# A change to a kernel

A Trainium2 kernel in Tile for eight cores. Each change is traced through the code before it is run; then its result is given, and at the end why.

## The inputs

From the reference program:

~~~python
kernel_name = 'mk_conv_preact_d2_conv_nchw384_25aa02'
def setup_float32(seed: int = 0):
    np.random.seed(seed)
    _w = jnp.asarray
    def _rec_inputs():
        import jax
        import jax.numpy as jnp
        _gk = jax.random.key(0)
        x = -0.0001538 + 1 * jax.random.normal(jax.random.fold_in(_gk, 1), (4, 384, 64, 64), jnp.float32)
        return x
    x = _rec_inputs()
    def _L0_conv_setup():
        import jax, jax.numpy as jnp
        import numpy as np
        DIM = 384
        D_STATE = 16
        D_CONV = 4
        EXPAND = 2
        D_INNER = EXPAND * DIM
        DT_RANK = DIM // 16
        B_SZ, H_SP, W_SP = (4, 64, 64)
        def _silu(v):
            return v * jax.nn.sigmoid(v)
        key = jax.random.key(0)
        ks = jax.random.split(key, 12)
        s = lambda k, shape, scale: jax.random.normal(k, shape, dtype=jnp.float32) * scale
        x = jax.random.normal(ks[0], (B_SZ, DIM, H_SP, W_SP), dtype=jnp.float32)
        inputs = {'x': x, 'ln_w': jnp.ones((DIM,), jnp.float32), 'ln_b': jnp.zeros((DIM,), jnp.float32), 'in_proj_w': s(ks[1], (2 * D_INNER, DIM), DIM ** (-0.5)), 'conv_w': s(ks[2], (D_INNER, 1, D_CONV), D_CONV ** (-0.5)), 'conv_b': s(ks[3], (D_INNER,), 0.02), 'x_proj_w': s(ks[4], (DT_RANK + 2 * D_STATE, D_INNER), D_INNER ** (-0.5)), 'dt_w': s(ks[5], (D_INNER, DT_RANK), DT_RANK ** (-0.5)), 'dt_b': s(ks[6], (D_INNER,), 0.5) - 4.0, 'A_log': jnp.log(jnp.broadcast_to(jnp.arange(1, D_STATE + 1, dtype=jnp.float32), (D_INNER, D_STATE))), 'D': jnp.ones((D_INNER,), jnp.float32), 'out_proj_w': s(ks[7], (DIM, D_INNER), D_INNER ** (-0.5))}
        return inputs
    _L0_conv_all = _L0_conv_setup()
    _L0_conv_in = {k: v for k, v in _L0_conv_all.items() if k in ('ln_w', 'ln_b', 'in_proj_w', 'conv_w', 'conv_b', 'x_proj_w', 'dt_w', 'dt_b', 'A_log', 'D', 'out_proj_w', )}
    del _L0_conv_all
    def _L1_conv_setup():
        import jax, jax.numpy as jnp
        import numpy as np
        K, P, S, HEADS = (3, 1, 2, 12)
        key = jax.random.key(0)
        ks = jax.random.split(key, 6)
        B, C, H, W = (8, 384, 64, 64)
        k4h = K ** 4 * HEADS
        return {'x': jax.random.normal(ks[0], (B, C, H, W), jnp.float32), 'attn_w': jax.random.normal(ks[1], (k4h, C), jnp.float32) * 0.02, 'attn_b': jnp.zeros((k4h,), jnp.float32), 'conv_w': jax.random.normal(ks[2], (K * K * C, C), jnp.float32) * np.sqrt(2.0 / (K * K * C)), 'proj_w': jax.random.normal(ks[3], (C, C), jnp.float32) * 0.02, 'proj_b': jnp.zeros((C,), jnp.float32)}
    _L1_conv_all = _L1_conv_setup()
    _L1_conv_in = {k: v for k, v in _L1_conv_all.items() if k in ('attn_w', 'attn_b', 'conv_w', 'proj_w', 'proj_b', )}
    del _L1_conv_all
    return {
        "x": x,
        "L0_conv_ln_w": _L0_conv_in["ln_w"],
        "L0_conv_ln_b": _L0_conv_in["ln_b"],
        "L0_conv_in_proj_w": _L0_conv_in["in_proj_w"],
        "L0_conv_conv_w": _L0_conv_in["conv_w"],
        "L0_conv_conv_b": _L0_conv_in["conv_b"],
        "L0_conv_x_proj_w": _L0_conv_in["x_proj_w"],
        "L0_conv_dt_w": _L0_conv_in["dt_w"],
        "L0_conv_dt_b": _L0_conv_in["dt_b"],
        "L0_conv_A_log": _L0_conv_in["A_log"],
        "L0_conv_D": _L0_conv_in["D"],
        "L0_conv_out_proj_w": _L0_conv_in["out_proj_w"],
        "L1_conv_attn_w": _L1_conv_in["attn_w"],
        "L1_conv_attn_b": _L1_conv_in["attn_b"],
        "L1_conv_conv_w": _L1_conv_in["conv_w"],
        "L1_conv_proj_w": _L1_conv_in["proj_w"],
        "L1_conv_proj_b": _L1_conv_in["proj_b"],
    }
def setup_inputs():
    return {k: jnp.asarray(v).astype(jnp.bfloat16) for k, v in setup_float32(0).items()}
~~~

## The kernel

This version passes the check below. Parts that the changes do not touch are left out, as marked.

~~~python
import numpy as np
import concourse.bass as bass
from concourse import mybir
from concourse.kernels.custom_comms import collective
BF = mybir.dt.bfloat16
F32 = mybir.dt.float32
ALU = mybir.AluOpType
ACT = mybir.ActivationFunctionType
AX = mybir.AxisListType
ET = mybir.EngineType
T = 512
NCH = 8
NS = 16
HEADS = 12
PAIRS = [[0, 1], [2, 3], [4, 5], [6, 7]]
def input_shard_spec():
    return {
        "x": (("core_a", "core_b"), None, None, None),
        "L0_conv_dt_w": ("hbm", None),
        "L0_conv_dt_b": ("hbm",),
        "L0_conv_A_log": ("hbm", None),
        "L0_conv_D": ("hbm",),
        "L0_conv_out_proj_w": (None, "hbm"),
    }
def _bf16(a):
    import ml_dtypes
    return np.asarray(a, dtype=np.float32).astype(ml_dtypes.bfloat16)
def kernel(tc, ins, outs):
# ... lines 29 to 31 left out
    V, S, G, PE = nc.vector, nc.scalar, nc.gpsimd, nc.tensor
    pid = sync.partition_id()
    hb = pid % 2
# ... lines 35 to 45 left out
    P_d = [nc.dram_tensor(f"part{k}", [384, T], BF, kind="Internal") for k in range(NCH)]
    R_d = [nc.dram_tensor(f"red{k}", [384, T], BF, kind="Internal") for k in range(NCH)]
    C_d = [nc.dram_tensor(f"cst{k}", [NS, T], BF, kind="Internal") for k in range(NCH)]
    attnT_d = nc.dram_tensor("attnT_d", [128, 3, 972], BF, kind="Internal")
    convT_d = nc.dram_tensor("convT_d", [9, 128, 3, 384], BF, kind="Internal")
    projT_d = nc.dram_tensor("projT_d", [128, 3, 384], BF, kind="Internal")
    X1_d = nc.dram_tensor("x1pad", [384, 68 * 64], BF, kind="Internal")
    with tc.sbuf_pool(name="keep", bufs=1) as keep:
        ident = keep.tile([128, 128], BF, name="ident")
        sync.dma_start(out=ident[:], in_=ident_d[:, :])
        flags = keep.tile([128, 4], F32, name="flags")
        sync.dma_start(out=flags[:], in_=flag_d[bass.ds(hb, 1), :, :].rearrange("a p f -> p (a f)"))
        ones_col = keep.tile([128, 1], BF, name="ones_col")
        V.memset(ones_col[:], 1.0)
        ones_row = keep.tile([1, 128], BF, name="ones_row")
        V.memset(ones_row[:], 1.0)
        onesm = keep.tile([128, 128], BF, name="onesm")
        V.memset(onesm[:], 1.0)
        epsc = keep.tile([128, 1], F32, name="epsc")
        V.memset(epsc[:], 1e-5)
        st2 = keep.tile([128, 3, NCH, 6], F32, name="st2")
        def gn_coeffs(pool, psum, mv, tag):
            gmask = pool.tile([128, 3, 384], F32, name=f"gmask_{tag}")
            sync.dma_start(out=gmask[:], in_=gmask_d[:, :, :].rearrange("t p c -> p t c"))
            e = pool.tile([128, 3, 2], F32, name=f"e_{tag}")
            sq = pool.tile([128, 3], F32, name=f"sq_{tag}")
            V.tensor_tensor(sq[:], mv[:, :, 0], mv[:, :, 0], ALU.mult)
            V.tensor_copy(e[:, :, 0], mv[:, :, 0])
            V.tensor_tensor(e[:, :, 1], mv[:, :, 1], sq[:], ALU.add)
            gp = psum.tile([128, 512], F32, name="m")
            for ct in range(3):
                for kt in range(3):
                    PE.matmul(gp[:, 2 * ct:2 * ct + 2], gmask[:, kt, 128 * ct:128 * ct + 128], e[:, kt, :],
                              start=(kt == 0), stop=(kt == 2))
            g = pool.tile([128, 3, 2], F32, name=f"g_{tag}")
            V.tensor_scalar(g[:].rearrange("p a b -> p (a b)"), gp[:, 0:6], 1.0 / 12.0, None, ALU.mult)
            var = pool.tile([128, 3], F32, name=f"var_{tag}")
            V.tensor_tensor(sq[:], g[:, :, 0], g[:, :, 0], ALU.mult)
            V.tensor_tensor(var[:], g[:, :, 1], sq[:], ALU.subtract)
            V.tensor_scalar(var[:], var[:], 0.0, None, ALU.max)
            std = pool.tile([128, 3], F32, name=f"std_{tag}")
            S.activation(std[:], var[:], ACT.Sqrt, bias=epsc[:])
            s = pool.tile([128, 3], F32, name=f"s_{tag}")
            V.reciprocal(s[:], std[:])
            b = pool.tile([128, 3], F32, name=f"b_{tag}")
            V.tensor_tensor(b[:], g[:, :, 0], s[:], ALU.mult)
            V.tensor_scalar(b[:], b[:], -1.0, None, ALU.mult)
            return s, b
        with tc.sbuf_pool(name="mw", bufs=1) as mw:
            inT = mw.tile([128, 3, 1152], BF, name="inT")
            wb = mw.tile([128, 9], F32, name="wb")
            xpT = mw.tile([128, 6, 56], BF, name="xpT")
            dtT = mw.tile([24, 384], BF, name="dtT")
            outT = mw.tile([128, 3, 384], BF, name="outT")
            cdiag = mw.tile([128, 6, 4, 128], BF, name="cdiag")
            convb = mw.tile([128, 6], F32, name="convb")
            dtb = mw.tile([128, 3], F32, name="dtb")
            aneg = mw.tile([128, 3, NS], F32, name="aneg")
            ddiag = mw.tile([128, 3, 128], BF, name="ddiag")
            fident = mw.tile([128, 128], BF, name="fident")
            sb1 = mw.tile([128, 6], F32, name="sb1")
            rstd = mw.tile([128, 32], BF, name="rstd")
            maskI = mw.tile([128, 128, 4], BF, name="maskI")
            V.tensor_copy(maskI[:], ident[:].unsqueeze(2).to_broadcast([128, 128, 4]))
            V.tensor_scalar(fident[:], ident[:], flags[:, 0:1], None, ALU.mult)
            with tc.sbuf_pool(name="pw", bufs=1) as pw, tc.psum_pool(name="pps", bufs=4) as pps:
                lnw = pw.tile([128, 3], BF, name="lnw")
                sync.dma_start(out=lnw[:], in_=ins["L0_conv_ln_w"].rearrange("(t p) -> p t", p=128))
                lnb = pw.tile([128, 3], BF, name="lnb")
                sync.dma_start(out=lnb[:], in_=ins["L0_conv_ln_b"].rearrange("(t p) -> p t", p=128))
                lnw32 = pw.tile([128, 3], F32, name="lnw32")
                V.tensor_copy(lnw32[:], lnw[:])
                wn = pw.tile([128, 9, 384], BF, name="wn")
                W = ins["L0_conv_in_proj_w"]
# ... lines 120 to 122 left out
                xpn = pw.tile([56, 2, 384], BF, name="xpn")
                for i, off in enumerate((hb * 384, (1 - hb) * 384)):
                    sync.dma_start(out=xpn[:, i, :], in_=ins["L0_conv_x_proj_w"][:, bass.ds(off, 384)])
                cwn = pw.tile([128, 6, 4], BF, name="cwn")
                cbn = pw.tile([128, 6], BF, name="cbn")
# ... lines 128 to 132 left out
                dtn = pw.tile([128, 3, 24], BF, name="dtn")
                sync.dma_start(out=dtn[:], in_=ins["L0_conv_dt_w"].rearrange("(t p) r -> p t r", p=128))
                dtbn = pw.tile([128, 3], BF, name="dtbn")
                sync.dma_start(out=dtbn[:], in_=ins["L0_conv_dt_b"].rearrange("(t p) -> p t", p=128))
                aln = pw.tile([128, 3, NS], BF, name="aln")
                sync.dma_start(out=aln[:], in_=ins["L0_conv_A_log"].rearrange("(t p) n -> p t n", p=128))
                dn = pw.tile([128, 3], BF, name="dn")
                sync.dma_start(out=dn[:], in_=ins["L0_conv_D"].rearrange("(t p) -> p t", p=128))
                on = pw.tile([128, 3, 384], BF, name="on")
                sync.dma_start(out=on[:], in_=ins["L0_conv_out_proj_w"].rearrange("(t p) d -> p t d", p=128))
                g_all = pw.tile([128, 3, 4096], BF, name="g_all")
# ... lines 144 to 147 left out
                st1 = pw.tile([128, 3, 8, 6], F32, name="st1")
                mv1 = pw.tile([128, 3, 2], F32, name="mv1")
# ... lines 150 to 156 left out
                gsq = pw.tile([128, 3, 4096], BF, name="gsq")
# ... lines 158 to 165 left out
                lnp = pps.tile([128, 512], F32, name="m")
# ... lines 167 to 172 left out
                mu = pw.tile([128, 64], F32, name="mu")
                V.tensor_scalar(mu[:], lnp[:, 0:64], 1.0 / 384.0, None, ALU.mult)
                mu2 = pw.tile([128, 32], F32, name="mu2")
# ... lines 176 to 178 left out
                sd = pw.tile([128, 32], F32, name="sd")
# ... lines 180 to 182 left out
                wT = pw.tile([128, 3, 1152], BF, name="wT")
                wS = pw.tile([128, 3, 1152], BF, name="wS")
                for ct in range(3):
                    for a, b in ((0, 5), (5, 9)):
                        tp = pps.tile([128, 1024], BF, name="m")
# ... lines 188 to 191 left out
                wbp = pps.tile([128, 512], F32, name="m")
# ... lines 193 to 197 left out
                for e0 in range(0, 1152, 384):
                    cm = pps.tile([128, 512], F32, name="m")
# ... lines 200 to 204 left out
                tp = pps.tile([128, 1024], BF, name="m")
# ... lines 206 to 208 left out
                tp = pps.tile([128, 1024], BF, name="m")
# ... lines 210 to 212 left out
                for j in range(3):
                    tp = pps.tile([128, 1024], BF, name="m")
# ... lines 215 to 217 left out
                cw32 = pw.tile([128, 6, 4], F32, name="cw32")
# ... lines 219 to 221 left out
                d32 = pw.tile([128, 3], F32, name="d32")
# ... lines 223 to 236 left out
            ):
                state = {}
                hs = [[mw.tile([128, T], BF, name=f"h{j}_{n}") for n in range(NS)] for j in range(3)]
                xbprev = {}
                def l1_weights():
                    aw = ins["L1_conv_attn_w"].rearrange("(hp q) c -> q hp c", q=9)
                    for q in range(9):
                        t = ma.tile([128, 384], BF, name="wload")
                        sync.dma_start(out=t[0:108, :], in_=aw[q])
                        tp = psm.tile([128, 1024], BF, name="m")
                        for ct in range(3):
                            PE.transpose(tp[:, 128 * ct:128 * ct + 108], t[0:108, 128 * ct:128 * ct + 128], ident[0:108, 0:108])
                        w = ma.tile([128, 3, 128], BF, name="wst")
# ... lines 250 to 252 left out
                    for k in range(9):
                        for ot in range(3):
                            t = ma.tile([128, 384], BF, name="wload")
                            r0 = 384 * k + 128 * ot
                            sync.dma_start(out=t[:], in_=ins["L1_conv_conv_w"][r0:r0 + 128, :])
                            tp = psm.tile([128, 1024], BF, name="m")
                            for ct in range(3):
                                PE.transpose(tp[:, 128 * ct:128 * ct + 128], t[:, 128 * ct:128 * ct + 128], ident[:])
                            w = ma.tile([128, 3, 128], BF, name="wst")
# ... lines 262 to 264 left out
                    for ot in range(3):
                        t = ma.tile([128, 384], BF, name="wload")
                        sync.dma_start(out=t[:], in_=ins["L1_conv_proj_w"][128 * ot:128 * ot + 128, :])
                        tp = psm.tile([128, 1024], BF, name="m")
                        for ct in range(3):
                            PE.transpose(tp[:, 128 * ct:128 * ct + 128], t[:, 128 * ct:128 * ct + 128], ident[:])
                        w = ma.tile([128, 3, 128], BF, name="wst")
# ... lines 272 to 274 left out
                def phase_a(k):
# ... lines 276 to 278 left out
                    rp = psm.tile([128, 512], F32, name="m")
# ... lines 280 to 283 left out
                    rb = ma.tile([128, T], BF, name="rb")
                    S.copy(rb[:], rp[:])
                    xo = ma.tile([128, 3, T], BF, name="xo")
                    sync.dma_start(out=xo[:], in_=xin[:, :, t0:t0 + T].rearrange("t p f -> p t f"))
                    d["xo"] = xo
                    xr = ma.tile([128, 3, T], BF, name="xr", bufs=1)
# ... lines 290 to 294 left out
                    for i in range(6):
                        p = psm.tile([128, 512], F32, name="m")
                        for ct in range(3):
                            PE.matmul(p[:], inT[:, ct, 128 * i:128 * i + 128], xr[:, ct, :], start=(ct == 0), stop=(ct == 2))
                        xt = ma.tile([128, T], BF, name=f"xb{i}")
# ... lines 300 to 304 left out
                    for i in range(6):
                        p = psm.tile([128, 512], F32, name="m")
# ... lines 307 to 315 left out
                        xct = ma.tile([128, T], BF, name=f"xc{i}", bufs=2 if i < 3 else 1)
# ... lines 317 to 322 left out
                    for j in range(3):
                        p = psm.tile([128, 512], F32, name="m")
                        for ct in range(3):
                            PE.matmul(p[:], inT[:, ct, 768 + 128 * j:896 + 128 * j], xr[:, ct, :], start=(ct == 0), stop=(ct == 2))
                        zt = ma.tile([128, T], BF, name=f"sz{j}")
# ... lines 328 to 330 left out
                    p = psm.tile([128, 512], F32, name="m")
                    for i in range(6):
                        PE.matmul(p[0:56, :], xpT[:, i, :], xc[i][:], start=(i == 0), stop=(i == 5))
                    xd = ma.tile([56, T], BF, name="xd")
# ... lines 335 to 337 left out
                    for h in range(4):
                        cb = ma.tile([128, 4, T], BF, name="cb", bufs=6)
                        sync.dma_start(out=cb[:], in_=C_d[k][4 * h:4 * h + 4, :].unsqueeze(0).to_broadcast([128, 4, T]))
                        d["cb"].append(cb)
                    bp = psm.tile([128, 1024], BF, name="m")
                    for tb in range(4):
                        PE.transpose(bp[:, 64 * tb:64 * tb + 56], xd[:, 128 * tb:128 * tb + 128], ident[0:56, 0:56])
                    bt = ma.tile([128, 4, NS], BF, name="bt")
                    V.tensor_copy(bt[:], bp[:, 0:256].rearrange("p (a b) -> p a b", b=64)[:, :, 24:40])
                    d["D"] = []
                    for h in range(4):
                        row = []
                        for tb in range(4):
                            dg = ma.tile([128, 128, 4], BF, name=f"dg{tb}", bufs=6)
# ... lines 352 to 357 left out
                    for j in range(3):
                        p = psm.tile([128, 512], F32, name="m")
                        PE.matmul(p[:], dtT[:, 128 * j:128 * j + 128], xd[0:24, :], start=True, stop=True)
                        dtt = ma.tile([128, T], BF, name=f"dt{j}")
                        S.activation(dtt[:], p[:], ACT.Softplus, bias=dtb[:, j:j + 1])
                        d["dt"].append(dtt)
                        u = ma.tile([128, T], BF, name=f"u{j}", bufs=1)
# ... lines 365 to 367 left out
                    uT = ma.tile([128, 4, 384], BF, name="uT")
                    for tb in range(0, 4, 2):
                        tp = psm.tile([128, 1024], BF, name="m")
# ... lines 371 to 377 left out
                def scans(k):
                    d = state[k]
                    yg, yps = [], []
                    for j in range(3):
                        yp = psy.tile([128, 512], F32, name=f"y{j}")
                        PE.matmul(yp[:], ddiag[:, j, :], d["xc"][j][:], start=True, stop=False)
                        yps.append(yp)
                    for n in range(NS):
                        for j in range(3):
                            a = ms.tile([128, T], F32, name="a", bufs=6)
                            S.activation(a[:], d["dt"][j][:], ACT.Exp, scale=aneg[:, j, n:n + 1])
                            bp = psb.tile([128, 512], F32, name="b")
# ... lines 390 to 394 left out
                            hc = ms.tile([128, T], BF, name="hc", bufs=4)
# ... lines 396 to 398 left out
                    for j in range(3):
                        g = ms.tile([128, T], BF, name=f"yg{j}", bufs=1)
# ... lines 401 to 403 left out
                    po = ms.tile([128, 3, T], BF, name="po", bufs=1)
                    for ct in range(3):
                        p = psm.tile([128, 512], F32, name="m")
# ... lines 407 to 412 left out
                    xs = ms.tile([128, 3, T], BF, name="xs", bufs=1)
# ... lines 414 to 418 left out
                zt = keep.tile([128, 3, 192], BF, name="zt")
# ... lines 420 to 423 left out
                with tc.manual_schedule(engines={ET.Activation}):
# ... lines 425 to 427 left out
                    for k in range(NCH):
                        pa = phase_a(k + 1) if k + 1 < NCH else iter(())
                        for i, _ in enumerate(scans(k)):
                            if i % 4 == 3 and i >= 3:
                                next(pa, None)
                            if i % 8 == 5 and k >= 1:
                                next(lw, None)
                        for _ in pa:
                            pass
                    for _ in lw:
                        pass
        with (
            tc.sbuf_pool(name="l1", bufs=1) as l1,
        ):
            projT = l1.tile([128, 3, 384], BF, name="projT")
            xf = l1.tile([128, 3, 35, 64], BF, name="xf")
            o_all = l1.tile([128, 3, 9, 544], BF, name="o_all")
            fin = l1.tile([128, 4, 3, 512], BF, name="fin")
            projb = l1.tile([128, 3], BF, name="projb")
            projb32 = l1.tile([128, 3], F32, name="projb32")
            with tc.sbuf_pool(name="la", bufs=1) as la, tc.sbuf_pool(name="lw", bufs=2) as lwk:
                attnT = la.tile([128, 3, 972], BF, name="attnT")
                sync.dma_start(out=attnT[:], in_=attnT_d[:, :, :])
                convT = la.tile([128, 3, 9, 384], BF, name="convT")
                for k in range(9):
                    sync.dma_start(out=convT[:, :, k, :], in_=convT_d[k])
                sync.dma_start(out=projT[:], in_=projT_d[:, :, :])
                ab = la.tile([1, 972], BF, name="abload")
                sync.dma_start(out=ab[:], in_=ins["L1_conv_attn_b"].rearrange("(o f) -> o f", o=1))
                attnb = la.tile([1, 972], BF, name="attnb")
                V.tensor_copy(attnb[:].rearrange("o (q h) -> o q h", q=9), ab[:].rearrange("o (h q) -> o q h", q=9))
                sync.dma_start(out=projb[:], in_=ins["L1_conv_proj_b"].rearrange("(t p) -> p t", p=128))
                V.tensor_copy(projb32[:], projb[:])
                mv2 = l1.tile([128, 3, 2], F32, name="mv2")
                for ct in range(3):
                    V.bn_aggr(mv2[:, ct, :], st2[:, ct, :, :].rearrange("p a b -> p (a b)"))
                sync.dma_start(out=xf[:].rearrange("p t r w -> p t (r w)"),
                               in_=X1_d.rearrange("(t p) f -> p t f", p=128)[:, :, bass.ds(hb * 2048, 35 * 64)])
                xn = la.tile([128, 3, 35, 66], BF, name="xn")
                G.memset(xn[:], 0.0)
                bd = [la.tile([128, 9, 14, 108], BF, name=f"bd{i}") for i in range(1)]
                for t in bd:
                    G.memset(t[:], 0.0)
                vg = la.tile([128, 39, 384], BF, name="vg")
                pooled = la.tile([128, 3, 17, 32], BF, name="pooled")
                with tc.psum_pool(name="lps0", bufs=2) as lps0:
                    s2, b2 = gn_coeffs(l1, lps0, mv2, "l1")
                for ct in range(3):
                    V.tensor_scalar(xn[:, ct, :, 1:65], xf[:, ct, :, :], s2[:, ct:ct + 1], b2[:, ct:ct + 1], ALU.mult, ALU.add)
                V.tensor_scalar(xn[:, :, 0, :], xn[:, :, 0, :], flags[:, 1:2], None, ALU.mult)
                for ct in range(3):
                    t1 = lwk.tile([128, 17, 64], BF, name="t1")
                    V.tensor_tensor(t1[:], xn[:, ct, 1:34:2, 1:65], xn[:, ct, 2:35:2, 1:65], ALU.add)
                    V.tensor_tensor(pooled[:, ct, :, :], t1[:, :, 0:64:2], t1[:, :, 1:64:2], ALU.add)
                pf = pooled[:].rearrange("p t r w -> p t (r w)")
                with (
                    tc.psum_pool(name="psl", bufs=1) as psl,
                    tc.psum_pool(name="psv", bufs=2) as psv,
                    tc.psum_pool(name="pso", bufs=2) as pso,
                ):
                    scale = float(32 ** -0.5)
                    def vconv(r0, nr):
                        m = 32 * nr
                        vt = lwk.tile([128, 9, 384], BF, name="vt")
                        for q in range(9):
                            ki, kj = q // 3, q % 3
                            p = psv.tile([128, 512], F32, name="v")
                            for ct in range(3):
                                for r in range(nr):
                                    PE.matmul(p[32 * r:32 * r + 32, 0:384], xn[:, ct, 2 * (r0 + r) + ki, kj:kj + 63:2],
                                              convT[:, ct, q, :], start=(ct == 0), stop=(ct == 2),
                                              tile_position=(0, 32 * r), skip_group_check=True)
                            if q % 2:
                                V.tensor_copy(vt[0:m, q, :], p[0:m, 0:384])
                            else:
                                S.copy(vt[0:m, q, :], p[0:m, 0:384])
                        pos0 = 32 * r0
                        pos = pos0
                        while pos < pos0 + m:
                            g = pos // 14
                            e = min(14 * g + 14, pos0 + m)
                            i0 = pos - 14 * g
                            sync.dma_start(out=vg[9 * i0:9 * i0 + 9 * (e - pos), g, :], in_=vt[pos - pos0:e - pos0, :, :])
                            pos = e
                    def attn(tl):
                        p0 = 126 * tl
                        m = min(126, 544 - p0)
                        lg = psl.tile([128, 1024], F32, name="lg")
                        for a, b in ((0, 512), (512, 972)):
                            for ct in range(3):
                                PE.matmul(lg[0:m, a:b], pf[:, ct, p0:p0 + m], attnT[:, ct, a:b], start=(ct == 0), stop=False)
                            PE.matmul(lg[0:m, a:b], ones_row[:, 0:m], attnb[:, a:b], start=False, stop=True)
                        mx = lwk.tile([128, 108], F32, name="mx")
                        V.tensor_reduce(mx[0:m, :], lg[0:m, 0:972].rearrange("p (q h) -> p h q", q=9), axis=AX.X, op=ALU.max)
                        sb = lwk.tile([128, 9, 108], F32, name="sb")
                        V.tensor_tensor(sb[0:m], lg[0:m, 0:972].rearrange("p (q h) -> p q h", q=9),
                                        mx[0:m, :].unsqueeze(1).to_broadcast([m, 9, 108]), ALU.subtract)
                        ex = lwk.tile([128, 9, 108], BF, name="ex")
                        S.activation(ex[0:m], sb[0:m], ACT.Exp, scale=scale)
                        sm = lwk.tile([128, 108], F32, name="sm")
                        V.tensor_reduce(sm[0:m, :], ex[0:m].rearrange("p q h -> p h q"), axis=AX.X, op=ALU.add)
                        rc = lwk.tile([128, 108], F32, name="rc")
                        V.reciprocal(rc[0:m, :], sm[0:m, :])
                        if tl == 4:
                            V.tensor_scalar(rc[0:m, :], rc[0:m, :], flags[0:m, 2:3], None, ALU.mult)
                        rcb = lwk.tile([128, 108], BF, name="rcb")
                        V.tensor_copy(rcb[0:m, :], rc[0:m, :])
                        at = lwk.tile([128, 9, 108], BF, name="at")
                        V.tensor_tensor(at[0:m], ex[0:m], rcb[0:m, :].unsqueeze(1).to_broadcast([m, 9, 108]), ALU.mult)
                        ng = (m + 13) // 14
                        for i in range(14):
                            cnt = len(range(i, m, 14))
                            if not cnt:
                                continue
                            for gg in range(cnt):
                                sync.dma_start(out=bd[0][9 * i:9 * i + 9, gg, i, :],
                                               in_=at[i + 14 * gg:i + 14 * gg + 1, :, :])
                        for gg in range(ng):
                            g = 9 * tl + gg
                            np_ = min(14, m - 14 * gg)
                            op = pso.tile([128, 3, 128], F32, name="o")
                            for h in range(HEADS):
                                hr = 32 * (h % 4)
                                PE.matmul(op[hr:hr + 32, h // 4, 0:9 * np_], vg[0:9 * np_, g, 32 * h:32 * h + 32],
                                          bd[0][0:9 * np_, gg, 0:np_, 9 * h:9 * h + 9], start=True, stop=True,
                                          tile_position=(0, hr), skip_group_check=True)
                            src = op[:, :, 0:9 * np_].rearrange("c t (i p) -> c t p i", p=9)
                            dst = o_all[:, :, :, 14 * g:14 * g + np_]
                            S.copy(dst, src)
                    vconv(0, 4)
                    for tl in range(5):
                        if tl < 4:
                            vconv(4 * tl + 4, 4 if tl < 3 else 1)
                        attn(tl)
            with tc.sbuf_pool(name="lg", bufs=1) as lgp, tc.psum_pool(name="psq", bufs=2) as psq:
                gat = lgp.tile([128, 4, 8, 3, 512], BF, name="gat", bufs=1)
                for rb in range(4):
                    m0 = 4 * rb
                    for ot in range(3):
                        p = psq.tile([128, 8, 64], F32, name="q")
                        mms = []
                        for ki in (1, 2, 0):
                            for kj in (1, 2, 0):
                                for ct in range(3):
                                    ms_ = m0 + (1 if ki == 0 else 0)
# ... lines 573 to 576 left out
                                    elif kj == 2:
                                        dst = p[:, ra:8:2, 1:64:2]
                                    else:
                                        rhs = rhs[:, :, 1:32]
                                        dst = p[:, ra:8:2, 1:62:2]
                                    mms.append((dst, projT[:, ct, 128 * ot:128 * ot + 128], rhs))
                        for n_, (o_, l_, r_) in enumerate(mms):
                            PE.matmul(o_, l_, r_, start=(n_ == 0), stop=(n_ == len(mms) - 1), skip_group_check=True)
                        V.scalar_tensor_tensor(fin[:, rb, ot, :], p[:].rearrange("p r w -> p (r w)"), projb32[:, ot:ot + 1],
                                               xf[:, ot, 1 + 8 * rb:9 + 8 * rb, :].rearrange("p r w -> p (r w)"),
                                               ALU.add, ALU.add)
                with tc.collective(replica_groups=[list(range(8))], shared_outs=[gat[:]], sems=4) as cc:
                    for rb in range(4):
                        inc = cc.remote_dma_broadcast_einops(
                            gat[:, rb].rearrange("p r t f -> p r (t f)"),
                            fin[:, rb].rearrange("p t f -> p (t f)"),
                            remote_sem=cc.sems[rb], repeat="R p f -> S p R f")
                        cc.wait_inc(cc.sems[rb], inc, acquire=[gat[:, rb]])
                for rb in range(4):
                    for b in range(4):
                        for hh in range(2):
                            r0 = 32 * hh + 8 * rb
                            sync.dma_start(
                                out=out[b, :, r0:r0 + 8, :].rearrange("(t p) h w -> p t (h w)", p=128),
                                in_=gat[:, rb, 2 * b + hh, :, :])
~~~

## The check

Each version is built for the chip and then run in the instruction-level simulator with its race detector on. The run must end, and the outputs must be finite and agree with the reference within bounds. A version can fail by a data race, a semaphore race, a deadlock, NaN or inf, wrong values, a read of memory that it has not written, or a refusal by the build. The simulator fills memory that was never written with NaN and refuses most reads of bytes that still belong to an earlier tile. Tile gives a tile its slot at its first write; tiles of one tag take their slots in the order in which the code first writes them, while other ready work may be reordered; a deadlock over slots is found when the kernel is built.

## Change 1, to the kernel above

~~~diff
--- before.py
+++ after.py
@@ -49,6 +49,13 @@
     attnT_d = nc.dram_tensor("attnT_d", [128, 3, 972], BF, kind="Internal")
     convT_d = nc.dram_tensor("convT_d", [9, 128, 3, 384], BF, kind="Internal")
     projT_d = nc.dram_tensor("projT_d", [128, 3, 384], BF, kind="Internal")
+    im = np.zeros((128, 14), np.float32)
+    for i in range(14):
+        im[9 * i:9 * i + 9, i] = 1.0
+    imask_d = nc.inline_tensor(im, name="imaskc")
+    v_d = [nc.dram_tensor(f"v{t}_d", [128, 9, 384], BF, kind="Internal") for t in range(5)]
+    at_d = [nc.dram_tensor(f"at{t}_d", [128, 9, 108], BF, kind="Internal") for t in range(5)]
+    gat_d = [nc.dram_tensor(f"gat{t}_d", [128, 8, 1536], BF, kind="Internal") for t in range(4)]
     X1_d = nc.dram_tensor("x1pad", [384, 68 * 64], BF, kind="Internal")
     with tc.sbuf_pool(name="keep", bufs=1) as keep:
         ident = keep.tile([128, 128], BF, name="ident")
@@ -437,131 +444,138 @@
                     for _ in lw:
                         pass
         with (
-            tc.sbuf_pool(name="l1", bufs=1) as l1,
+            tc.sbuf_pool(name="la", bufs=1) as la, tc.sbuf_pool(name="lw", bufs=2) as lwk,
         ):
-            projT = l1.tile([128, 3, 384], BF, name="projT")
-            xf = l1.tile([128, 3, 35, 64], BF, name="xf")
-            o_all = l1.tile([128, 3, 9, 544], BF, name="o_all")
-            fin = l1.tile([128, 4, 3, 512], BF, name="fin")
-            projb = l1.tile([128, 3], BF, name="projb")
-            projb32 = l1.tile([128, 3], F32, name="projb32")
-            with tc.sbuf_pool(name="la", bufs=1) as la, tc.sbuf_pool(name="lw", bufs=2) as lwk:
-                attnT = la.tile([128, 3, 972], BF, name="attnT")
-                sync.dma_start(out=attnT[:], in_=attnT_d[:, :, :])
-                convT = la.tile([128, 3, 9, 384], BF, name="convT")
-                for k in range(9):
-                    sync.dma_start(out=convT[:, :, k, :], in_=convT_d[k])
-                sync.dma_start(out=projT[:], in_=projT_d[:, :, :])
-                ab = la.tile([1, 972], BF, name="abload")
-                sync.dma_start(out=ab[:], in_=ins["L1_conv_attn_b"].rearrange("(o f) -> o f", o=1))
-                attnb = la.tile([1, 972], BF, name="attnb")
-                V.tensor_copy(attnb[:].rearrange("o (q h) -> o q h", q=9), ab[:].rearrange("o (h q) -> o q h", q=9))
-                sync.dma_start(out=projb[:], in_=ins["L1_conv_proj_b"].rearrange("(t p) -> p t", p=128))
-                V.tensor_copy(projb32[:], projb[:])
-                mv2 = l1.tile([128, 3, 2], F32, name="mv2")
+            projT = la.tile([128, 3, 384], BF, name="projT")
+            attnT = la.tile([128, 3, 972], BF, name="attnT")
+            convT = la.tile([128, 3, 9, 384], BF, name="convT")
+            xf = la.tile([128, 3, 35, 64], BF, name="xf")
+            xn = la.tile([128, 3, 35, 66], BF, name="xn")
+            o_all = la.tile([128, 3, 9, 544], BF, name="o_all")
+            projb = la.tile([128, 3], BF, name="projb")
+            projb32 = la.tile([128, 3], F32, name="projb32")
+            ab = la.tile([1, 972], BF, name="abload")
+            attnb = la.tile([1, 972], BF, name="attnb")
+            pooled = la.tile([128, 3, 17, 32], BF, name="pooled")
+            imask = la.tile([128, 14], F32, name="imask")
+            G.memset(xn[:], 0.0)
+            S.dma_start(out=attnT[:], in_=attnT_d[:, :, :])
+            for k in range(9):
+                (sync, S)[k % 2].dma_start(out=convT[:, :, k, :], in_=convT_d[k])
+            S.dma_start(out=projT[:], in_=projT_d[:, :, :])
+            S.dma_start(out=ab[:], in_=ins["L1_conv_attn_b"].rearrange("(o f) -> o f", o=1))
+            S.dma_start(out=projb[:], in_=ins["L1_conv_proj_b"].rearrange("(t p) -> p t", p=128))
+            S.dma_start(out=imask[:], in_=imask_d[:, :])
+            V.tensor_copy(attnb[:].rearrange("o (q h) -> o q h", q=9), ab[:].rearrange("o (h q) -> o q h", q=9))
+            V.tensor_copy(projb32[:], projb[:])
+            mv2 = la.tile([128, 3, 2], F32, name="mv2")
+            for ct in range(3):
+                V.bn_aggr(mv2[:, ct, :], st2[:, ct, :, :].rearrange("p a b -> p (a b)"))
+            sync.dma_start(out=xf[:].rearrange("p t r w -> p t (r w)"),
+                           in_=X1_d.rearrange("(t p) f -> p t f", p=128)[:, :, bass.ds(hb * 2048, 35 * 64)])
+            with tc.psum_pool(name="lps0", bufs=2) as lps0:
+                s2, b2 = gn_coeffs(la, lps0, mv2, "l1")
+            for r0, r1 in ((0, 9), (9, 35)):
                 for ct in range(3):
-                    V.bn_aggr(mv2[:, ct, :], st2[:, ct, :, :].rearrange("p a b -> p (a b)"))
-                sync.dma_start(out=xf[:].rearrange("p t r w -> p t (r w)"),
-                               in_=X1_d.rearrange("(t p) f -> p t f", p=128)[:, :, bass.ds(hb * 2048, 35 * 64)])
-                xn = la.tile([128, 3, 35, 66], BF, name="xn")
-                G.memset(xn[:], 0.0)
-                bd = [la.tile([128, 9, 14, 108], BF, name=f"bd{i}") for i in range(1)]
-                for t in bd:
-                    G.memset(t[:], 0.0)
-                vg = la.tile([128, 39, 384], BF, name="vg")
-                pooled = la.tile([128, 3, 17, 32], BF, name="pooled")
-                with tc.psum_pool(name="lps0", bufs=2) as lps0:
-                    s2, b2 = gn_coeffs(l1, lps0, mv2, "l1")
+                    V.tensor_scalar(xn[:, ct, r0:r1, 1:65], xf[:, ct, r0:r1, :], s2[:, ct:ct + 1], b2[:, ct:ct + 1],
+                                    ALU.mult, ALU.add)
+                if r0 == 0:
+                    V.tensor_scalar(xn[:, :, 0, :], xn[:, :, 0, :], flags[:, 1:2], None, ALU.mult)
+                a0, a1 = (0, 4) if r0 == 0 else (4, 17)
                 for ct in range(3):
-                    V.tensor_scalar(xn[:, ct, :, 1:65], xf[:, ct, :, :], s2[:, ct:ct + 1], b2[:, ct:ct + 1], ALU.mult, ALU.add)
-                V.tensor_scalar(xn[:, :, 0, :], xn[:, :, 0, :], flags[:, 1:2], None, ALU.mult)
-                for ct in range(3):
-                    t1 = lwk.tile([128, 17, 64], BF, name="t1")
-                    V.tensor_tensor(t1[:], xn[:, ct, 1:34:2, 1:65], xn[:, ct, 2:35:2, 1:65], ALU.add)
-                    V.tensor_tensor(pooled[:, ct, :, :], t1[:, :, 0:64:2], t1[:, :, 1:64:2], ALU.add)
-                pf = pooled[:].rearrange("p t r w -> p t (r w)")
-                with (
-                    tc.psum_pool(name="psl", bufs=1) as psl,
-                    tc.psum_pool(name="psv", bufs=2) as psv,
-                    tc.psum_pool(name="pso", bufs=2) as pso,
-                ):
-                    scale = float(32 ** -0.5)
-                    def vconv(r0, nr):
-                        m = 32 * nr
-                        vt = lwk.tile([128, 9, 384], BF, name="vt")
-                        for q in range(9):
-                            ki, kj = q // 3, q % 3
-                            p = psv.tile([128, 512], F32, name="v")
-                            for ct in range(3):
-                                for r in range(nr):
-                                    PE.matmul(p[32 * r:32 * r + 32, 0:384], xn[:, ct, 2 * (r0 + r) + ki, kj:kj + 63:2],
-                                              convT[:, ct, q, :], start=(ct == 0), stop=(ct == 2),
-                                              tile_position=(0, 32 * r), skip_group_check=True)
-                            if q % 2:
-                                V.tensor_copy(vt[0:m, q, :], p[0:m, 0:384])
-                            else:
-                                S.copy(vt[0:m, q, :], p[0:m, 0:384])
-                        pos0 = 32 * r0
-                        pos = pos0
-                        while pos < pos0 + m:
-                            g = pos // 14
-                            e = min(14 * g + 14, pos0 + m)
-                            i0 = pos - 14 * g
-                            sync.dma_start(out=vg[9 * i0:9 * i0 + 9 * (e - pos), g, :], in_=vt[pos - pos0:e - pos0, :, :])
-                            pos = e
-                    def attn(tl):
-                        p0 = 126 * tl
-                        m = min(126, 544 - p0)
-                        lg = psl.tile([128, 1024], F32, name="lg")
-                        for a, b in ((0, 512), (512, 972)):
-                            for ct in range(3):
-                                PE.matmul(lg[0:m, a:b], pf[:, ct, p0:p0 + m], attnT[:, ct, a:b], start=(ct == 0), stop=False)
-                            PE.matmul(lg[0:m, a:b], ones_row[:, 0:m], attnb[:, a:b], start=False, stop=True)
-                        mx = lwk.tile([128, 108], F32, name="mx")
-                        V.tensor_reduce(mx[0:m, :], lg[0:m, 0:972].rearrange("p (q h) -> p h q", q=9), axis=AX.X, op=ALU.max)
-                        sb = lwk.tile([128, 9, 108], F32, name="sb")
-                        V.tensor_tensor(sb[0:m], lg[0:m, 0:972].rearrange("p (q h) -> p q h", q=9),
-                                        mx[0:m, :].unsqueeze(1).to_broadcast([m, 9, 108]), ALU.subtract)
-                        ex = lwk.tile([128, 9, 108], BF, name="ex")
-                        S.activation(ex[0:m], sb[0:m], ACT.Exp, scale=scale)
-                        sm = lwk.tile([128, 108], F32, name="sm")
-                        V.tensor_reduce(sm[0:m, :], ex[0:m].rearrange("p q h -> p h q"), axis=AX.X, op=ALU.add)
-                        rc = lwk.tile([128, 108], F32, name="rc")
-                        V.reciprocal(rc[0:m, :], sm[0:m, :])
-                        if tl == 4:
-                            V.tensor_scalar(rc[0:m, :], rc[0:m, :], flags[0:m, 2:3], None, ALU.mult)
-                        rcb = lwk.tile([128, 108], BF, name="rcb")
-                        V.tensor_copy(rcb[0:m, :], rc[0:m, :])
-                        at = lwk.tile([128, 9, 108], BF, name="at")
-                        V.tensor_tensor(at[0:m], ex[0:m], rcb[0:m, :].unsqueeze(1).to_broadcast([m, 9, 108]), ALU.mult)
-                        ng = (m + 13) // 14
-                        for i in range(14):
-                            cnt = len(range(i, m, 14))
-                            if not cnt:
-                                continue
-                            for gg in range(cnt):
-                                sync.dma_start(out=bd[0][9 * i:9 * i + 9, gg, i, :],
-                                               in_=at[i + 14 * gg:i + 14 * gg + 1, :, :])
-                        for gg in range(ng):
-                            g = 9 * tl + gg
-                            np_ = min(14, m - 14 * gg)
-                            op = pso.tile([128, 3, 128], F32, name="o")
-                            for h in range(HEADS):
-                                hr = 32 * (h % 4)
-                                PE.matmul(op[hr:hr + 32, h // 4, 0:9 * np_], vg[0:9 * np_, g, 32 * h:32 * h + 32],
-                                          bd[0][0:9 * np_, gg, 0:np_, 9 * h:9 * h + 9], start=True, stop=True,
-                                          tile_position=(0, hr), skip_group_check=True)
-                            src = op[:, :, 0:9 * np_].rearrange("c t (i p) -> c t p i", p=9)
-                            dst = o_all[:, :, :, 14 * g:14 * g + np_]
-                            S.copy(dst, src)
-                    vconv(0, 4)
-                    for tl in range(5):
-                        if tl < 4:
-                            vconv(4 * tl + 4, 4 if tl < 3 else 1)
-                        attn(tl)
-            with tc.sbuf_pool(name="lg", bufs=1) as lgp, tc.psum_pool(name="psq", bufs=2) as psq:
-                gat = lgp.tile([128, 4, 8, 3, 512], BF, name="gat", bufs=1)
-                for rb in range(4):
+                    t1 = lwk.tile([128, 13, 64], BF, name="t1")
+                    V.tensor_tensor(t1[:, 0:a1 - a0, :], xn[:, ct, 1 + 2 * a0:1 + 2 * a1:2, 1:65],
+                                    xn[:, ct, 2 + 2 * a0:2 + 2 * a1 - 1:2, 1:65], ALU.add)
+                    V.tensor_tensor(pooled[:, ct, a0:a1, :], t1[:, 0:a1 - a0, 0:64:2], t1[:, 0:a1 - a0, 1:64:2], ALU.add)
+            pf = pooled[:].rearrange("p t r w -> p t (r w)")
+            with (
+                tc.psum_pool(name="psl", bufs=1) as psl,
+                tc.psum_pool(name="psv", bufs=2) as psv,
+                tc.psum_pool(name="pso", bufs=2) as pso,
+                tc.psum_pool(name="psq", bufs=2) as psq,
+                tc.collective(replica_groups=[list(range(8))], shared_outs=[g_[:, :, :] for g_ in gat_d], sems=4) as cc,
+            ):
+                scale = float(32 ** -0.5)
+                def vconv(tl):
+                    r0, nr = 4 * tl, (4 if tl < 4 else 1)
+                    m = 32 * nr
+                    vt = lwk.tile([128, 9, 384], BF, name="vt")
+                    for q in range(9):
+                        ki, kj = q // 3, q % 3
+                        p = psv.tile([128, 512], F32, name="v")
+                        for ct in range(3):
+                            for r in range(nr):
+                                PE.matmul(p[32 * r:32 * r + 32, 0:384], xn[:, ct, 2 * (r0 + r) + ki, kj:kj + 63:2],
+                                          convT[:, ct, q, :], start=(ct == 0), stop=(ct == 2),
+                                          tile_position=(0, 32 * r), skip_group_check=True)
+                        if q % 2:
+                            V.tensor_copy(vt[0:m, q, :], p[0:m, 0:384])
+                        else:
+                            S.copy(vt[0:m, q, :], p[0:m, 0:384])
+                    sync.dma_start(out=v_d[tl][0:m], in_=vt[0:m])
+                def attn(tl):
+                    p0 = 128 * tl
+                    m = min(128, 544 - p0)
+                    lg = psl.tile([128, 1024], F32, name="lg")
+                    for a, b in ((0, 512), (512, 972)):
+                        for ct in range(3):
+                            PE.matmul(lg[0:m, a:b], pf[:, ct, p0:p0 + m], attnT[:, ct, a:b], start=(ct == 0), stop=False)
+                        PE.matmul(lg[0:m, a:b], ones_row[:, 0:m], attnb[:, a:b], start=False, stop=True)
+                    mx = lwk.tile([128, 108], F32, name="mx")
+                    V.tensor_reduce(mx[0:m, :], lg[0:m, 0:972].rearrange("p (q h) -> p h q", q=9), axis=AX.X, op=ALU.max)
+                    sb = lwk.tile([128, 9, 108], F32, name="sb", bufs=1)
+                    V.tensor_tensor(sb[0:m], lg[0:m, 0:972].rearrange("p (q h) -> p q h", q=9),
+                                    mx[0:m, :].unsqueeze(1).to_broadcast([m, 9, 108]), ALU.subtract)
+                    ex = lwk.tile([128, 9, 108], BF, name="ex", bufs=1)
+                    S.activation(ex[0:m], sb[0:m], ACT.Exp, scale=scale)
+                    sm = lwk.tile([128, 108], F32, name="sm")
+                    V.tensor_reduce(sm[0:m, :], ex[0:m].rearrange("p q h -> p h q"), axis=AX.X, op=ALU.add)
+                    rc = lwk.tile([128, 108], F32, name="rc")
+                    V.reciprocal(rc[0:m, :], sm[0:m, :])
+                    if tl == 4:
+                        V.tensor_scalar(rc[0:m, :], rc[0:m, :], flags[0:m, 2:3], None, ALU.mult)
+                    rcb = lwk.tile([128, 108], BF, name="rcb")
+                    V.tensor_copy(rcb[0:m, :], rc[0:m, :])
+                    at = lwk.tile([128, 9, 108], BF, name="at")
+                    V.tensor_tensor(at[0:m], ex[0:m], rcb[0:m, :].unsqueeze(1).to_broadcast([m, 9, 108]), ALU.mult)
+                    sync.dma_start(out=at_d[tl][0:m], in_=at[0:m])
+                def regroup(tl):
+                    vg = lwk.tile([128, 9, 384], BF, name="vg")
+                    ag = lwk.tile([128, 9, 108], BF, name="ag")
+                    q0 = 126 * tl
+                    for dst, src in ((vg, v_d), (ag, at_d)):
+                        for g in range(9 if tl < 4 else 3):
+                            pos, end = q0 + 14 * g, min(q0 + 14 * g + 14, 544)
+                            while pos < end:
+                                e = min(end, 128 * (pos // 128) + 128)
+                                i0 = pos - q0 - 14 * g
+                                b0 = pos % 128
+                                (sync, S)[g % 2].dma_start(
+                                    out=dst[9 * i0:9 * (i0 + e - pos), g, :],
+                                    in_=src[pos // 128][b0:b0 + e - pos].rearrange("i q f -> (i q) f"))
+                                pos = e
+                    return vg, ag
+                def mix(tl, vg, ag):
+                    bd = lwk.tile([128, 14, 9, 108], BF, name="bd", bufs=1)
+                    ng = 9 if tl < 4 else 3
+                    for i in range(14):
+                        if i % 4 == 3:
+                            S.activation(bd[0:126, i, 0:ng, :], ag[0:126, 0:ng, :], ACT.Copy, scale=imask[0:126, i:i + 1])
+                        else:
+                            V.tensor_scalar(bd[0:126, i, 0:ng, :], ag[0:126, 0:ng, :], imask[0:126, i:i + 1], None, ALU.mult)
+                    for gg in range(ng):
+                        g0 = 126 * tl + 14 * gg
+                        np_ = min(14, 544 - g0)
+                        op = pso.tile([128, 3, 128], F32, name="o")
+                        for h in range(HEADS):
+                            hr = 32 * (h % 4)
+                            PE.matmul(op[hr:hr + 32, h // 4, 0:9 * np_], vg[0:9 * np_, gg, 32 * h:32 * h + 32],
+                                      bd[0:9 * np_, 0:np_, gg, 9 * h:9 * h + 9], start=True, stop=True,
+                                      tile_position=(0, hr), skip_group_check=True)
+                        src = op[:, :, 0:9 * np_].rearrange("c t (i p) -> c t p i", p=9)
+                        S.copy(o_all[:, :, :, g0:g0 + np_], src)
+                def project(rb):
+                    fin = lwk.tile([128, 3, 512], BF, name="fin")
                     m0 = 4 * rb
                     for ot in range(3):
                         p = psq.tile([128, 8, 64], F32, name="q")
@@ -582,20 +596,33 @@
                                     mms.append((dst, projT[:, ct, 128 * ot:128 * ot + 128], rhs))
                         for n_, (o_, l_, r_) in enumerate(mms):
                             PE.matmul(o_, l_, r_, start=(n_ == 0), stop=(n_ == len(mms) - 1), skip_group_check=True)
-                        V.scalar_tensor_tensor(fin[:, rb, ot, :], p[:].rearrange("p r w -> p (r w)"), projb32[:, ot:ot + 1],
+                        V.scalar_tensor_tensor(fin[:, ot, :], p[:].rearrange("p r w -> p (r w)"), projb32[:, ot:ot + 1],
                                                xf[:, ot, 1 + 8 * rb:9 + 8 * rb, :].rearrange("p r w -> p (r w)"),
                                                ALU.add, ALU.add)
-                with tc.collective(replica_groups=[list(range(8))], shared_outs=[gat[:]], sems=4) as cc:
-                    for rb in range(4):
-                        inc = cc.remote_dma_broadcast_einops(
-                            gat[:, rb].rearrange("p r t f -> p r (t f)"),
-                            fin[:, rb].rearrange("p t f -> p (t f)"),
-                            remote_sem=cc.sems[rb], repeat="R p f -> S p R f")
-                        cc.wait_inc(cc.sems[rb], inc, acquire=[gat[:, rb]])
-                for rb in range(4):
+                    return cc.remote_dma_broadcast_einops(
+                        gat_d[rb].rearrange("p r f -> p r f"), fin[:].rearrange("p t f -> p (t f)"),
+                        remote_sem=cc.sems[rb], repeat="R p f -> S p R f")
+                def store(rb, inc):
+                    cc.wait_inc(cc.sems[rb], inc, acquire=[gat_d[rb][:, :, :]])
                     for b in range(4):
                         for hh in range(2):
                             r0 = 32 * hh + 8 * rb
-                            sync.dma_start(
+                            (sync, S)[hh].dma_start(
                                 out=out[b, :, r0:r0 + 8, :].rearrange("(t p) h w -> p t (h w)", p=128),
-                                in_=gat[:, rb, 2 * b + hh, :, :])
+                                in_=gat_d[rb][:, 2 * b + hh, :].rearrange("p (t f) -> p t f", t=3))
+                incs = {}
+                attn(0)
+                vconv(0)
+                pend = regroup(0)
+                for tl in range(5):
+                    if tl < 4:
+                        attn(tl + 1)
+                        vconv(tl + 1)
+                    nxt = regroup(tl + 1) if tl < 4 else None
+                    mix(tl, *pend)
+                    pend = nxt
+                    if tl >= 1:
+                        incs[tl - 1] = project(tl - 1)
+                    if tl >= 2:
+                        store(tl - 2, incs[tl - 2])
+                store(3, incs[3])
~~~

### Trace

**Step 1. The diff, hunk by hunk.**
- DRAM names: adds `imask_d` (inline, [128,14]), `v_d[0..4]`, `at_d[0..4]`, `gat_d[0..3]`.
- Pools: `l1` goes. `la` (bufs=1) and `lwk` (bufs=2) now span the whole phase.
- Loads: part of them move to `S.dma_start`; `imask` is a new tile.
- Normalise and pool: split into rows (0,9) and (9,35), `t1` becomes [128,13,64].
- PSUM: `psl`, `psv`, `pso`, `psq` and the collective are open together.
- `vconv` and `attn`: 128-position tiles, written to `v_d` and `at_d`.
- `regroup`: new tags `vg`, `ag`, filled from DRAM in groups of 14 positions.
- `mix`: `bd` is computed from `ag` and `imask` instead of a zeroed buffer with DMA blocks.
- `project`/`store`: `fin` rotates over two slots; the broadcast goes to `gat_d[rb]` under `cc.sems[rb]`.
- Driver loop: software pipelining of all of the above.

**Step 2. Space.** PSUM: `lg` is 4096 bytes, so two banks; `v`, `o` (1536 bytes) and `q` (2048 bytes) take two banks each. The sum is 8 of 8, and `lps0` has closed before. SBUF per partition: `la` holds 2304 + 5832 + 20736 + 13440 + 13860 + 29376 + 1944 + 1944 + 3264 plus `gmask` 4608 and small tiles, about 98 KB. `lwk` holds `t1` 3328, `vt` 13824, `sb` 3888, `ex` 1944, `at` 3888, `vg` 13824, `ag` 3888, `bd` 27216, `fin` 6144 and about 3 KB of statistics, about 81 KB. Near 180 KB plus a few KB of `keep`, this stays well under the roughly 208 KiB that the Trainium skill's SBUF page gives as usable.

**Step 3. Are the split slices right?** First trip, a0=0, a1=4: `1:9:2` gives rows 1,3,5,7 and `2:9:2` gives 2,4,6,8, all inside normalised rows 0..8. Second trip, a0=4, a1=17: `9:35:2` gives 9..33 and `10:35:2` gives 10..34, 13 rows each, equal to the `t1` extent. The flag multiply on row 0 stays in the first trip. Column borders of `xn` come from `G.memset(xn[:], 0.0)`. The shapes agree.

**Step 4. Is every position in DRAM before `regroup` takes it?** `regroup(0)` takes positions 0..125 from `v_d[0]`, `at_d[0]`, written by `attn(0)` and `vconv(0)`. `regroup(1)` takes 126..251: g=0 splits at 128 into two positions from block 0 (rows 126,127) and twelve from block 1, written by `attn(1)`, `vconv(1)` just before. `regroup(4)` takes 504..543: eight from block 3 and the rest from block 4, which has m=32 rows, positions 512..543. Each block is written under the same name before the read in code order, and Tile derives the semaphores from that order. No read precedes its write.

**Step 5. Does `regroup` fill all of `ag` that `mix` reads?** The fill is `out=dst[9 * i0:9 * (i0 + e - pos), g, :]`, with `end = min(q0 + 14 * g + 14, 544)`.
- tl=0: g=0 has pos 0, end 14, rows 0..125; g=8 has pos 112, end 126, rows 0..125. All nine groups are full.
- tl=2: q0=252. g=0 has pos 252, e=256, i0=0, rows 0..35; then pos 256, i0=4, e=266, rows 36..125. Full.
- tl=4: q0=504, three groups. g=0: pos 504, e=512, rows 0..71; then pos 512, i0=8, e=518, rows 72..125. g=1: 518..532, rows 0..125. g=2: pos 532, end = min(546, 544) = 544, twelve positions, i0=0, so rows 0..107 only.

Rows 108..125 of `ag[:, 2, :]` in the tl=4 tile have no writer. `vg` has the same gap.

**Step 6. Who reads those rows?** For `vg`, the matmul takes `vg[0:9 * np_, gg, ...]` with np_ = min(14, 544 − 532) = 12, so rows 0..107: inside the fill. For `ag`, `mix` reads
`V.tensor_scalar(bd[0:126, i, 0:ng, :], ag[0:126, 0:ng, :], imask[0:126, i:i + 1], None, ALU.mult)`
with ng=3 at tl=4, and the `S.activation` branch reads the same range. That includes rows 108..125 of group 2, for all 14 values of i. Neither branch narrows the partition range by np_.

**Step 7. What is in those bytes?** `ag` has bufs=2 and is first written once per tl, so tl=4 is the fifth tile and returns to a slot that earlier tiles held, under plain rotation that of tl=2. There all 126 rows were written, so the bytes hold tl=2's attention values: finite, but another tile's. No memset on `ag` exists to claim them for the new tile. Masking by `imask` zeros and the narrower matmul (`bd[0:9 * np_, ...]`) would keep them out of the result, but the read itself takes place and is of bytes the current tile has not written. The stated check refuses such a read.

**Step 8. Remaining operands of `mix`.** `imask` row 9i+q, column i is 1 and the rest 0, so `bd[9i+q, i, g, :]` holds `ag`. It is F32 [P,1], legal as scalar and as scale; the ScalarE page allows per-partition scale operands. The matmul's moving operand `bd[.., 0:np_, gg, 9h:9h+9]` has np_·9 columns, matching `op[..., 0:9 * np_]`. This is sound.

**Step 9. Does `project` have its inputs?** `project(rb)` uses `o_all` up to row 4rb+4, that is positions below 128rb+160. It runs after `mix(rb+1)`, which reaches 126(rb+2) = 126rb+252. For rb=0: 160 against 252; for rb=3: 544 against 544. Enough.

**Step 10. Slots and collective.** `regroup(tl+1)` is called before `mix(tl)`: two `vg`/`ag` tiles live, two slots, no cycle. `bd` with one slot is released by the matmuls of its own `mix`. `fin` of rb=2 needs the slot of rb=0, whose reader is the broadcast already issued; `store(0)` precedes `project(2)` in code. Each `cc.sems[rb]` has one broadcast and one wait, and each `gat_d[rb]` is filled once, so no semaphore is shared by two in-flight rounds. Reading goes through `acquire=[gat_d[rb][:, :, :]]`. The broadcast into DRAM has the same [128,8,1536] shape as the former tile view; the Trainium skill does not say anything against DRAM here.

**Step 11. Weighing.** One fault stands out: at tl=4, `mix` reads `ag[108:126, 2, :]`, which `regroup(4)` never writes. It occurs on every schedule and on every core, since 544 − 532 = 12 is fixed. Nothing earlier in the code has shown a refusal, race or stall. The forecast is that the build goes through and the run stops at the first `tensor_scalar` or `activation` of `mix(4)` on a read of bytes the tile has not written.

Verdict before the run: it reads memory that it has not written, or goes out of bounds (chance of passing: 5 in 100).

### Result

The version read memory that it had not written, or went out of bounds.

~~~text
concourse.bass_interp.WorkerFailure: Worker process crashed during simulation: 1 (exit code 1), 3 (exit code 1), 4 (exit code 1), 5 (exit code 1), 6 (exit code 1), 7 (exit code 1), 8 (exit code 1)
Worker 1 raised RuntimeError: Attempt to read data for sbuf tensor ag_9041 (id: 1450) accessed memory that's potentially conflicting with
- ag_8304 (line 544, id: 1426)
(The other workers' errors are in this exception's `raised`, and on stderr.)
~~~

## Why change 1 failed

Another version passed the same check. Against the failing version (the hunks that bear on the fault; 2 others are left out):

~~~diff
--- before.py
+++ after.py
@@ -538,22 +538,20 @@
                     V.tensor_copy(rcb[0:m, :], rc[0:m, :])
                     at = lwk.tile([128, 9, 108], BF, name="at")
                     V.tensor_tensor(at[0:m], ex[0:m], rcb[0:m, :].unsqueeze(1).to_broadcast([m, 9, 108]), ALU.mult)
-                    sync.dma_start(out=at_d[tl][0:m], in_=at[0:m])
+                    sync.dma_start(out=at_d[p0:p0 + m], in_=at[0:m])
                 def regroup(tl):
                     vg = lwk.tile([128, 9, 384], BF, name="vg")
                     ag = lwk.tile([128, 9, 108], BF, name="ag")
                     q0 = 126 * tl
-                    for dst, src in ((vg, v_d), (ag, at_d)):
-                        for g in range(9 if tl < 4 else 3):
-                            pos, end = q0 + 14 * g, min(q0 + 14 * g + 14, 544)
-                            while pos < end:
-                                e = min(end, 128 * (pos // 128) + 128)
-                                i0 = pos - q0 - 14 * g
-                                b0 = pos % 128
-                                (sync, S)[g % 2].dma_start(
-                                    out=dst[9 * i0:9 * (i0 + e - pos), g, :],
-                                    in_=src[pos // 128][b0:b0 + e - pos].rearrange("i q f -> (i q) f"))
-                                pos = e
+                    if tl == 4:
+                        V.memset(ag[:, 2, :], 0.0)
+                    for dst, src, eng in ((ag, at_d, S), (vg, v_d, sync)):
+                        ng, rem = (9, 0) if tl < 4 else (2, 12)
+                        eng.dma_start(out=dst[0:126, 0:ng, :],
+                                      in_=src[q0:q0 + 14 * ng].rearrange("(g i) q f -> (i q) g f", i=14))
+                        if rem:
+                            eng.dma_start(out=dst[0:9 * rem, ng, :],
+                                          in_=src[q0 + 14 * ng:q0 + 14 * ng + rem].rearrange("i q f -> (i q) f"))
                     return vg, ag
                 def mix(tl, vg, ag):
                     bd = lwk.tile([128, 14, 9, 108], BF, name="bd", bufs=1)
~~~

The message names a read of `ag_9041` that meets bytes of the earlier tile `ag_8304`. At tl=4, `regroup` fills three groups of `ag`. Group 2 starts at 504 + 28 = 532, and `end` is min(546, 544) = 544, so twelve positions arrive and `out=dst[9 * i0:9 * (i0 + e - pos), g, :]` writes rows 0..107. `mix` then reads `ag[0:126, 0:ng, :]` with ng=3, in both the `V.tensor_scalar` and the `S.activation` branch. Rows 108..125 of group 2 have no writer in this tile. Tag `ag` has two slots, so the fifth tile likely reuses the slot of the third, whose bytes remain there. The deciding rule is the check's own: most reads of bytes that still belong to an earlier tile are refused, and this is one of them.

In the repair, `if tl == 4: V.memset(ag[:, 2, :], 0.0)` writes all 128 rows of group 2 before the DMAs. That gives the bytes an owner and a defined value, so the read is cured. The single `at_d`/`v_d` tensors and the merged DMAs reshape the transfers and change which queue issues them; they still write only rows 0..107 of group 2, so the memset alone closes the gap.

On a chip the stale values would be harmless: the matmul takes `bd[0:9 * np_, ...]` with np_=12, rows 0..107, and each row of `bd` depends only on the same row of `ag`. Only the checker objects (not run).

The trace in hindsight. The forecast was right and by the true cause. Steps 5 to 7 decided it: twelve positions, rows 0..107 written, 126 rows read, slot of an earlier `ag` tile. The three groups, the end at 544, the 18 unwritten rows and the 8 PSUM banks recount as stated. The "about 98 KB" and "about 81 KB" of step 2 are rough, but leave ample room. The message confirms that the leftover bytes count as another tile's. The printed hunks of the passing version do not touch the broadcast into `gat_d`, the slot counts or the semaphore waits of step 10, and that version passed, which speaks for them under the check. Steps 4 and 10 leaned on Tile deriving order from the code, as documented. Step 9 took the rows of `o_all` that `project` reads from `ms_`, while the lines that form `rhs` are left out; the fault itself rests on printed lines only.

To carry over. When a zeroed buffer filled by exact-size copies is replaced by a masked compute over a fixed partition range, compare that range with the rows the short last group actually writes in its rotating tile; a mask or a narrower later matmul does not make the read of unwritten bytes acceptable to the check.
